# A change to a kernel

A Trainium2 kernel in raw Bass. Each change is traced through the code before it is run; then its result is given, and at the end why.

## The inputs

From the reference program:

~~~python
kernel_name = 'mk_prb_d1_jaxref_r8_6bd542'
~~~

The reference program's inputs, by name, type and shape:

~~~text
L0_attn_x: float32 [8, 512, 128]
L0_attn_delta: float32 [128, 2, 1]
L0_attn_alpha: float32 [128, 2, 1]
L0_attn_beta: float32 [128, 2, 1]
L0_attn_gamma: float32 [128, 2]
L0_attn_omega: float32 [128]
L0_ffn_Wg: float32 [4, 128, 4]
L0_ffn_bg: float32 [4, 4]
L0_ffn_W1: float32 [4, 128, 512]
L0_ffn_b1: float32 [4, 512]
L0_ffn_W2: float32 [4, 512, 128]
L0_ffn_b2: float32 [4, 128]
~~~

## The kernel

This version passes the check below.

~~~python
from contextlib import ExitStack
import concourse.bass as bass
from concourse import mybir
F32 = mybir.dt.float32
F32R = mybir.dt.float32r
ALU = mybir.AluOpType
ACT = mybir.ActivationFunctionType
AX_X = mybir.AxisListType.X
def ema_and_routed_ffn_kernel(nc, x, delta, alpha, beta, gamma, omega, Wg, bg, W1, b1, W2, b2, out):
    B, T, H = x.shape
    R, _, E = Wg.shape
    F = W1.shape[2]
    N = delta.shape[1]
    P = 128
    FC = F // P
    STEPS = E * FC
    TILES = T // P
    NTILES = B * TILES
    PAIRS = B // 2
    SLOTS = B * R
    LAG = 3
    ZR = 4
    YR = 2
    TR = 4
    CH = B * T // (SLOTS // 2)
    HALVES = T // CH
    LN_EPS = 1e-05
    EMA_SCALE = (1.0 / N) ** 0.5
    ROWS = E * FC + E + 1
    assert H == P and T == 512 and SLOTS % 2 == 0 and HALVES == 2 and STEPS == 16
    HI_ON_DVE = (3, 7, 11, 15)
    HI_ON_ACT = [j for j in range(STEPS) if j not in HI_ON_DVE]
    x_v = x.rearrange("b (t p) h -> b p t h", p=P)
    out_v = out.rearrange("b (t p) h -> b p t h", p=P)
    with ExitStack() as ctx:
        def sb(name, shape, dt=F32):
            return ctx.enter_context(nc.sbuf_tensor(name, shape, dt))
        def sem(name):
            return ctx.enter_context(nc.semaphore(name))
        x_tok = sb("x_tok", [P, NTILES, H])
        xn_T = sb("xn_T", [P, B * T])
        state = sb("state", [P, B * T])
        attn_T = sb("attn_T", [P, B * T])
        xn_tok = attn_T[:].rearrange("p (b t h) -> p b t h", b=B, t=TILES)
        w1_raw = sb("w1_raw", [P, E, F])
        w2_raw = sb("w2_raw", [P, E, FC, H])
        w1_hi = sb("w1_hi", [P, E, F], F32R)
        w1_lo = sb("w1_lo", [P, E, F], F32R)
        w2_hi = sb("w2_hi", [P, E, FC, H], F32R)
        w2_lo = sb("w2_lo", [P, E, FC, H], F32R)
        wg_raw = sb("wg_raw", [P, R, E])
        wg_split = sb("wg_split", [P, R, 2, E], F32R)
        bg_bc = sb("bg_bc", [P, R, E])
        rows = sb("rows", [ROWS, P])
        cols = sb("cols", [P, ROWS])
        cur_hi = sb("cur_hi", [P, 2, T], F32R)
        cur_lo = sb("cur_lo", [P, 2, T], F32R)
        h_hi = sb("h_hi", [P, ZR, T], F32R)
        h_lo = sb("h_lo", [P, ZR, T], F32R)
        lg = sb("lg", [P, TILES, E])
        top1 = sb("top1", [P, TILES])
        beats = sb("beats", [P, TILES, E, E])
        ties = sb("ties", [P, TILES, E, E])
        rank = sb("rank", [P, TILES, E])
        half_sel = sb("half_sel", [P, TILES, E])
        below = sb("below", [P, TILES, E])
        below_sel = sb("below_sel", [P, TILES, E])
        gap = sb("gap", [P, TILES])
        gate_arg = sb("gate_arg", [P, TILES, E])
        gate_tanh = sb("gate_tanh", [P, TILES, E])
        gate_w = sb("gate_w", [P, TILES, E])
        gate_hi = sb("gate_hi", [P, TILES, E], F32R)
        gate_split = sb("gate_split", [P, TILES, 2, E])
        gate_T = sb("gate_T", [2 * E, T], F32R)
        gate_bc = sb("gate_bc", [P, 2, E, T])
        weighted = sb("weighted", [P, TR, T])
        ident = sb("ident", [P, P])
        lower = sb("lower", [P, E, E])
        pick_f32 = sb("pick_f32", [2 * E, E, P])
        pick = sb("pick", [2 * E, E, P], F32R)
        bn = sb("bn", [P, NTILES, 6])
        mv = sb("mv", [P, NTILES, 2])
        var_eps = sb("var_eps", [P, NTILES])
        std = sb("std", [P, NTILES])
        rstd = sb("rstd", [P, NTILES])
        ema_in = sb("ema_in", [P, 4, N])
        ema_e = sb("ema_e", [P, 2, N])
        ema_s = sb("ema_s", [P, 2, N])
        ema_pa = sb("ema_pa", [P, N])
        ema_q = sb("ema_q", [P, N])
        ema_c = sb("ema_c", [P, 3, N])
        omega_half = sb("omega_half", [P, 1])
        q_tab = sb("q_tab", [P, N, T])
        zeros = sb("zeros", [P, T])
        ema = sb("ema", [P, N, 1 + CH])
        pre = sb("pre", [P, CH])
        pre_tanh = sb("pre_tanh", [P, CH])
        warm = sb("warm", [P, 1])
        z = ctx.enter_context(nc.psum_tensor("z", [P, ZR, T], F32))
        y = ctx.enter_context(nc.psum_tensor("y", [P, YR, T], F32))
        misc = ctx.enter_context(nc.psum_tensor("misc", [P, 2, T], F32))
        b1_col = cols[:, 0:E * FC]
        b2_col = cols[:, E * FC:E * FC + E]
        omega_col = cols[:, E * FC + E:ROWS]
        x_in = [sem(f"x_in{b}") for b in range(B)]
        w1_in = [sem(f"w1_in{e}") for e in range(E)]
        w2_in = [sem(f"w2_in{e}") for e in range(E)]
        rows_in = sem("rows_in")
        small_in = sem("small_in")
        out_done = sem("out_done")
        consts = sem("consts")
        pick_ready = sem("pick_ready")
        stats = sem("stats")
        std_ready = sem("std_ready")
        rstd_ready = sem("rstd_ready")
        xn_ready = sem("xn_ready")
        xnT_psum = sem("xnT_psum")
        xnT_ready = sem("xnT_ready")
        state_ready = sem("state_ready")
        cols_psum = sem("cols_psum")
        cols_ready = sem("cols_ready")
        w_hi = sem("w_hi")
        w_lo = sem("w_lo")
        wg_ready = sem("wg_ready")
        ema_exp = sem("ema_exp")
        ema_chain = sem("ema_chain")
        q_ready = sem("q_ready")
        z_full = sem("z_full")
        gelu_done = sem("gelu_done")
        hi_act = sem("hi_act")
        hi_dve = sem("hi_dve")
        lo_done = sem("lo_done")
        y_full = sem("y_full")
        combined = sem("combined")
        added = sem("added")
        cur_hi_ready = sem("cur_hi_ready")
        cur_ready = sem("cur_ready")
        lg_psum = sem("lg_psum")
        gate_step = sem("gate_step")
        gap_done = sem("gap_done")
        tanh_done = sem("tanh_done")
        gate_ready = sem("gate_ready")
        gateT_psum = sem("gateT_psum")
        gateT_ready = sem("gateT_ready")
        bc_psum = sem("bc_psum")
        bc_ready = sem("bc_ready")
        ema_step = sem("ema_step")
        pre_tanh_done = sem("pre_tanh_done")
        final_T = sem("final_T")
        final_psum = sem("final_psum")
        final_ready = sem("final_ready")
        GATE_STEPS = 12
        EMA_STEPS = 7
        def wait(eng, s, value):
            if not isinstance(value, int) or value > 0:
                eng.wait_ge(s, value)
        def block_of(k, parity):
            turn = (k - parity) // 2
            return 2 * (turn // R) + parity, turn % R
        def tokens(b, size=T):
            return bass.ds(b * size, size)
        def run_slots(eng, slot):
            slot(0, 0, first=True)
            with eng.Fori(0, SLOTS // 2 - 1) as i:
                slot(2 * i + 1, 1)
                slot(2 * i + 2, 0)
            slot(SLOTS - 1, 1, last=True)
        block = ctx.enter_context(nc.Block())
        @block.sync
        def _(sp):
            for b in range(B):
                sp.dma_start(x_tok[:, b * TILES:(b + 1) * TILES, :], x_v[b]).then_inc(x_in[b], 16)
            for e in range(E):
                sp.dma_start(w2_raw[:, e], W2[e].rearrange("(c p) h -> p c h", p=P)).then_inc(w2_in[e], 16)
            for b in range(B):
                sp.wait_ge(final_ready, b + 1)
                sp.dma_start(out_v[b], x_tok[:, b * TILES:(b + 1) * TILES, :]).then_inc(out_done, 16)
            sp.wait_ge(out_done, 16 * B)
        @block.gpsimd
        def _(pool):
            start_reg = pool.alloc_register("start_reg")
            pool.memset(ident[:], 0.0).then_inc(consts, 1)
            pool.wait_ge(consts, 1)
            pool.affine_select(out=ident[:], in_=ident[:], compare_op=ALU.not_equal, fill=1.0, base=0,
                               pattern=[[-1, P]], channel_multiplier=1).then_inc(consts, 1)
            pool.memset(lower[:], 0.0).then_inc(consts, 1)
            pool.wait_ge(consts, 3)
            pool.affine_select(out=lower[:], in_=lower[:], compare_op=ALU.is_ge, fill=1.0, base=0,
                               pattern=[[-1, E], [1, E]], channel_multiplier=0).then_inc(consts, 1)
            pool.memset(pick_f32[:], 0.0).then_inc(consts, 1)
            pool.wait_ge(consts, 5)
            pool.affine_select(out=pick_f32[:], in_=pick_f32[:], compare_op=ALU.not_equal, fill=1.0, base=0,
                               pattern=[[-1, E], [0, P]], channel_multiplier=1).then_inc(consts, 1)
            pool.wait_ge(consts, 6)
            pool.affine_select(out=pick_f32[:], in_=pick_f32[:], compare_op=ALU.not_equal, fill=1.0, base=-E,
                               pattern=[[-1, E], [0, P]], channel_multiplier=1).then_inc(consts, 1)
            pool.memset(zeros[:], 0.0).then_inc(consts, 1)
            pool.memset(ema[:, :, 0:1], 0.0).then_inc(consts, 1)
            def tokens_after_wait(b):
                if isinstance(b, int):
                    return tokens(b)
                pool.reg_mov(start_reg, b * T)
                return bass.ds(pool.snap(start_reg, min_val=0, max_val=(B - 1) * T), T)
            def split_state(k, b, parity):
                pool.wait_ge(cur_hi_ready, k + 1)
                at = tokens_after_wait(b)
                pool.tensor_tensor(cur_lo[:, parity, :], state[:, at],
                                   cur_hi[:, parity, :].bitcast(F32), ALU.subtract).then_inc(cur_ready, 1)
            for b in range(B):
                pool.wait_ge(xnT_ready, b + 1)
                pool.tensor_copy(state[:, tokens(b)], xn_T[:, tokens(b)]).then_inc(state_ready, 1)
                if b == 0:
                    split_state(0, 0, 0)
            for e in range(E):
                pool.wait_ge(w_hi, 2 * e + 1)
                pool.tensor_tensor(w1_lo[:, e], w1_raw[:, e], w1_hi[:, e].bitcast(F32),
                                   ALU.subtract).then_inc(w_lo, 1)
                pool.wait_ge(w_hi, 2 * e + 2)
                pool.tensor_tensor(w2_lo[:, e], w2_raw[:, e], w2_hi[:, e].bitcast(F32),
                                   ALU.subtract).then_inc(w_lo, 1)
            pool.wait_ge(q_ready, 1)
            pool.wait_ge(consts, 8)
            for n in range(N):
                pool.tensor_scalar(q_tab[:, n, :], zeros[:], ema_q[:, n:n + 1], None, ALU.add).then_inc(consts, 1)
            pool.wait_ge(consts, 9 + N)
            pool.memset(q_tab[:, :, 0:1], 0.0).then_inc(q_ready, 1)
            def slot(k, parity, first=False, last=False):
                b, _ = block_of(k, parity)
                if not first:
                    prev, _ = block_of(k - 1, 1 - parity)
                    pool.wait_ge(combined, E * k)
                    pool.wait_ge(added, E * k - 1)
                    at = tokens_after_wait(prev)
                    pool.tensor_tensor(state[:, at], state[:, at], weighted[:, E - 1, :],
                                       ALU.add).then_inc(added, 1)
                if not last:
                    nxt, _ = block_of(k + 1, 1 - parity)
                    split_state(k + 1, nxt, 1 - parity)
                for e in range(E - 1):
                    pool.wait_ge(combined, E * k + e + 1)
                    wait(pool, added, E * k + e)
                    at = tokens_after_wait(b)
                    pool.tensor_tensor(state[:, at], state[:, at], weighted[:, e, :],
                                       ALU.add).then_inc(added, 1)
            run_slots(pool, slot)
            pool.wait_ge(combined, E * SLOTS)
            pool.wait_ge(added, E * SLOTS - 1)
            pool.tensor_tensor(state[:, tokens(B - 1)], state[:, tokens(B - 1)], weighted[:, E - 1, :],
                               ALU.add).then_inc(added, 1)
        @block.scalar
        def _(act):
            for b, v in enumerate((delta, alpha)):
                act.dma_start(ema_in[:, b, :], v.rearrange("d n o -> d (n o)")).then_inc(small_in, 16)
            act.dma_start(w1_raw[:, 0], W1[0]).then_inc(w1_in[0], 16)
            act.dma_start(rows[0:E * FC, :], b1.rearrange("e (c p) -> (e c) p", p=P)).then_inc(rows_in, 16)
            act.dma_start(rows[E * FC:E * FC + E, :], b2).then_inc(rows_in, 16)
            act.dma_start(rows[E * FC + E:ROWS, :], omega.rearrange("(o p) -> o p", o=1)).then_inc(rows_in, 16)
            act.dma_start(wg_raw[:], Wg.rearrange("r h e -> h r e")).then_inc(small_in, 16)
            act.dma_start(bg_bc[:].rearrange("p r e -> p (r e)"),
                          bg.rearrange("r e -> (r e)").partition_broadcast(P)).then_inc(small_in, 16)
            act.dma_start(ema_in[:, 2, :], beta.rearrange("d n o -> d (n o)")).then_inc(small_in, 16)
            act.dma_start(ema_in[:, 3, :], gamma).then_inc(small_in, 16)
            for e in range(1, E):
                act.dma_start(w1_raw[:, e], W1[e]).then_inc(w1_in[e], 16)
            act.wait_ge(small_in, 16 * 6)
            nc.scalar.activation(ema_e[:], ema_in[:, 0:2, :], ACT.Exp, scale=-1.0).then_inc(ema_exp, 1)
            for b in range(B):
                act.wait_ge(stats, 3 * b + 3)
                nc.scalar.activation(std[:, b * TILES:(b + 1) * TILES], var_eps[:, b * TILES:(b + 1) * TILES],
                                     ACT.Sqrt).then_inc(std_ready, 1)
            act.wait_ge(consts, 2)
            nc.scalar.activation(warm[:], ident[:, 0:1], ACT.Gelu_apprx_tanh)
            def split_state_hi(k, b, parity):
                nc.scalar.copy(cur_hi[:, parity, :], state[:, tokens(b)]).then_inc(cur_hi_ready, 1)
            act.wait_ge(cols_psum, 1)
            nc.scalar.copy(cols[:], misc[:, 1, 0:ROWS]).then_inc(cols_ready, 1)
            for b in range(B):
                act.wait_ge(xnT_psum, b + 1)
                nc.scalar.copy(xn_T[:, tokens(b)], misc[:, 0, :] if b % 2 == 0 else y[:, 0, :]).then_inc(xnT_ready, 1)
                if b == 0:
                    act.wait_ge(state_ready, 1)
                    split_state_hi(0, 0, 0)
                    for e in range(E):
                        act.wait_ge(w1_in[e], 16)
                        nc.scalar.copy(w1_hi[:, e], w1_raw[:, e]).then_inc(w_hi, 1)
                        act.wait_ge(w2_in[e], 16)
                        nc.scalar.copy(w2_hi[:, e], w2_raw[:, e]).then_inc(w_hi, 1)
            act.wait_ge(consts, 7)
            nc.scalar.copy(pick[:], pick_f32[:]).then_inc(pick_ready, 1)
            def gate_tanh_of(k):
                act.wait_ge(gate_step, GATE_STEPS * (k + 1))
                nc.scalar.activation(gate_tanh[:], gate_arg[:], ACT.Tanh).then_inc(tanh_done, 1)
            def gate_T_copy(k):
                act.wait_ge(gateT_psum, k + 1)
                wait(act, bc_psum, E * k)
                nc.scalar.copy(gate_T[:], misc[0:2 * E, 1, :]).then_inc(gateT_ready, 1)
            gate_tanh_of(0)
            gate_T_copy(0)
            def slot(k, parity, first=False, last=False):
                for j in range(0, STEPS, 2):
                    for i in (j, j + 1):
                        act.wait_ge(z_full, STEPS * k + i + 1)
                        nc.scalar.activation(z[:, i % ZR, :], z[:, i % ZR, :], ACT.Gelu_apprx_tanh,
                                             bias=b1_col[:, i:i + 1]).then_inc(gelu_done, 1)
                    for i in (j, j + 1):
                        if i in HI_ON_ACT:
                            act.wait_ge(gelu_done, STEPS * k + i + 1)
                            nc.scalar.copy(h_hi[:, i % ZR, :], z[:, i % ZR, :]).then_inc(hi_act, 1)
                    if j < E:
                        for e in (j, j + 1):
                            act.wait_ge(bc_psum, E * k + e + 1)
                            if not first and e == 0:
                                act.wait_ge(combined, E * (k - 1))
                            nc.scalar.copy(gate_bc[:, parity, e, :], misc[:, e % 2, :]).then_inc(bc_ready, 1)
                    if j == 4 and not last:
                        nxt, _ = block_of(k + 1, 1 - parity)
                        if first:
                            act.wait_ge(state_ready, 2)
                        else:
                            act.wait_ge(added, E * k)
                            act.wait_ge(z_full, STEPS * k)
                        split_state_hi(k + 1, nxt, 1 - parity)
                    if j == 8 and parity == 1:
                        c = (k - 1) // 2
                        act.wait_ge(ema_step, EMA_STEPS * (c + 1) - 1)
                        nc.scalar.activation(pre_tanh[:], pre[:], ACT.Tanh).then_inc(pre_tanh_done, 1)
                    if j == 12 and not last:
                        gate_tanh_of(k + 1)
                if not last:
                    gate_T_copy(k + 1)
            run_slots(act, slot)
        @block.vector
        def _(dve):
            def ln_stats(b):
                t0 = b * TILES
                dve.wait_ge(x_in[b], 16)
                for t in range(t0, t0 + TILES):
                    ins = dve.bn_stats(bn[:, t, :], x_tok[:, t, :])
                ins.then_inc(stats, 1)
                dve.wait_ge(stats, 3 * b + 1)
                for t in range(t0, t0 + TILES):
                    ins = dve.bn_aggr(mv[:, t, :], bn[:, t, :])
                ins.then_inc(stats, 1)
                dve.wait_ge(stats, 3 * b + 2)
                dve.tensor_scalar(var_eps[:, t0:t0 + TILES], mv[:, t0:t0 + TILES, 1], LN_EPS, None,
                                  ALU.add).then_inc(stats, 1)
            def ln_apply(b):
                t0 = b * TILES
                dve.wait_ge(std_ready, b + 1)
                dve.reciprocal(rstd[:, t0:t0 + TILES], std[:, t0:t0 + TILES]).then_inc(rstd_ready, 1)
                dve.wait_ge(rstd_ready, b + 1)
                for t in range(TILES):
                    ins = dve.tensor_scalar(xn_tok[:, b, t, :], x_tok[:, t0 + t, :], mv[:, t0 + t, 0:1],
                                            rstd[:, t0 + t:t0 + t + 1], ALU.subtract, ALU.mult)
                ins.then_inc(xn_ready, 1)
            ln_stats(0)
            ln_stats(1)
            ln_apply(0)
            for b in range(2, B):
                ln_stats(b)
                ln_apply(b - 1)
            ln_apply(B - 1)
            dve.wait_ge(small_in, 16 * 6)
            dve.tensor_copy(wg_split[:, :, 0, :], wg_raw[:]).then_inc(wg_ready, 1)
            dve.wait_ge(wg_ready, 1)
            dve.tensor_tensor(wg_split[:, :, 1, :], wg_raw[:], wg_split[:, :, 0, :].bitcast(F32),
                              ALU.subtract).then_inc(wg_ready, 1)
            dve.wait_ge(ema_exp, 1)
            dve.tensor_scalar(ema_s[:], ema_e[:], 1.0, None, ALU.add).then_inc(ema_chain, 1)
            dve.wait_ge(ema_chain, 1)
            dve.reciprocal(ema_e[:], ema_s[:]).then_inc(ema_chain, 1)
            dve.wait_ge(ema_chain, 2)
            dve.tensor_tensor(ema_pa[:], ema_e[:, 0, :], ema_e[:, 1, :], ALU.mult).then_inc(ema_chain, 1)
            dve.wait_ge(ema_chain, 3)
            dve.tensor_scalar(ema_q[:], ema_pa[:], -1.0, 1.0, ALU.mult, ALU.add).then_inc(q_ready, 1)
            dve.tensor_tensor(ema_c[:, 0, :], ema_e[:, 0, :], ema_in[:, 2, :], ALU.mult).then_inc(ema_chain, 1)
            dve.tensor_scalar(ema_c[:, 1, :], ema_in[:, 3, :], EMA_SCALE, 0.5, ALU.mult,
                              ALU.mult).then_inc(ema_chain, 1)
            dve.wait_ge(ema_chain, 5)
            dve.tensor_tensor(ema_c[:, 2, :], ema_c[:, 0, :], ema_c[:, 1, :], ALU.mult).then_inc(ema_chain, 1)
            dve.wait_ge(cols_ready, 1)
            dve.tensor_scalar(omega_half[:], omega_col, 0.5, None, ALU.mult).then_inc(ema_chain, 1)
            def gate_ops(k, rnd):
                g0 = GATE_STEPS * k
                def logits_a():
                    dve.wait_ge(lg_psum, k + 1)
                    bias = bg_bc[:, bass.ds(rnd, 1), :].broadcast_to([P, TILES, E])
                    dve.tensor_tensor(lg[:], lg_ps[:, :, 0, :], bias, ALU.add).then_inc(gate_step, 1)
                def logits_b():
                    dve.wait_ge(gate_step, g0 + 1)
                    dve.tensor_tensor(lg[:], lg_ps[:, :, 1, :], lg[:], ALU.add).then_inc(gate_step, 1)
                def top():
                    dve.wait_ge(gate_step, g0 + 2)
                    dve.tensor_reduce(top1[:], lg[:], AX_X, ALU.max).then_inc(gate_step, 1)
                def rank_beats():
                    other = lg[:].unsqueeze(2).broadcast_to([P, TILES, E, E])
                    mine = lg[:].unsqueeze(3).broadcast_to([P, TILES, E, E])
                    dve.tensor_tensor(beats[:], other, mine, ALU.is_gt).then_inc(gate_step, 1)
                def rank_ties():
                    other = lg[:].unsqueeze(2).broadcast_to([P, TILES, E, E])
                    mine = lg[:].unsqueeze(3).broadcast_to([P, TILES, E, E])
                    dve.tensor_tensor(ties[:], other, mine, ALU.is_equal).then_inc(gate_step, 1)
                def rank_low_ties():
                    dve.wait_ge(gate_step, g0 + 5)
                    dve.tensor_tensor(ties[:], ties[:], lower[:].unsqueeze(1).broadcast_to([P, TILES, E, E]),
                                      ALU.mult).then_inc(gate_step, 1)
                def rank_all():
                    dve.wait_ge(gate_step, g0 + 6)
                    dve.tensor_tensor(beats[:], beats[:], ties[:], ALU.add).then_inc(gate_step, 1)
                def ranks():
                    dve.wait_ge(gate_step, g0 + 7)
                    dve.tensor_reduce(rank[:], beats[:], AX_X, ALU.add).then_inc(gate_step, 1)
                def distance():
                    dve.tensor_tensor(below[:], lg[:], top1[:].unsqueeze(2).broadcast_to([P, TILES, E]),
                                      ALU.subtract).then_inc(gate_step, 1)
                def selected():
                    dve.wait_ge(gate_step, g0 + 9)
                    dve.tensor_scalar(half_sel[:], rank[:], 2.0, 0.5, ALU.is_lt, ALU.mult).then_inc(gate_step, 1)
                    dve.wait_ge(gate_step, g0 + 10)
                    dve.tensor_tensor(below_sel[:], below[:], half_sel[:], ALU.mult).then_inc(gate_step, 1)
                def softmax_arg():
                    dve.wait_ge(gate_step, g0 + 11)
                    dve.tensor_reduce(gap[:], below_sel[:], AX_X, ALU.add).then_inc(gap_done, 1)
                    dve.wait_ge(gap_done, k + 1)
                    dve.tensor_tensor(gate_arg[:], below[:], gap[:].unsqueeze(2).broadcast_to([P, TILES, E]),
                                      ALU.subtract).then_inc(gate_step, 1)
                return [[logits_a, logits_b], [top, rank_beats], [rank_ties, rank_low_ties], [rank_all, ranks],
                        [distance, selected], [softmax_arg]]
            def gate_weights(k):
                dve.wait_ge(tanh_done, k + 1)
                dve.scalar_tensor_tensor(out=gate_w[:], in0=gate_tanh[:], scalar=1.0, in1=half_sel[:],
                                         op0=ALU.add, op1=ALU.mult).then_inc(gate_ready, 1)
                dve.wait_ge(gate_ready, 4 * k + 1)
                dve.tensor_copy(gate_hi[:], gate_w[:]).then_inc(gate_ready, 1)
                dve.wait_ge(gate_ready, 4 * k + 2)
                dve.tensor_copy(gate_split[:, :, 0, :], gate_hi[:].bitcast(F32)).then_inc(gate_ready, 1)
                dve.tensor_tensor(gate_split[:, :, 1, :], gate_w[:], gate_hi[:].bitcast(F32),
                                  ALU.subtract).then_inc(gate_ready, 1)
            lg_ps = misc[:, 1, 0:TILES * 2 * E].rearrange("p (t s e) -> p t s e", t=TILES, s=2)
            for ops in gate_ops(0, 0):
                for op in ops:
                    op()
            gate_weights(0)
            def combine(k, e, parity):
                dve.wait_ge(y_full, E * k + e + 1)
                dve.wait_ge(bc_ready, E * k + e + 1)
                wait(dve, added, E * k + e + 1 - TR)
                dve.scalar_tensor_tensor(out=weighted[:, e, :], in0=y[:, e % YR, :], scalar=b2_col[:, e:e + 1],
                                         in1=gate_bc[:, parity, e, :], op0=ALU.add,
                                         op1=ALU.mult).then_inc(combined, 1)
            def attention(c):
                s0 = EMA_STEPS * c
                chunk = tokens(c, CH)
                half = tokens(c % HALVES, CH)
                def scan(n):
                    def op():
                        dve.wait_ge(q_ready, 2)
                        wait(dve, ema_step, s0)
                        dve.tensor_tensor_scan(ema[:, n, 1:1 + CH], q_tab[:, n, half], xn_T[:, chunk],
                                               ema[:, n, 0:1], ALU.mult, ALU.add).then_inc(ema_step, 1)
                    return op
                def residual():
                    dve.tensor_scalar(pre[:], xn_T[:, chunk], omega_half[:], None, ALU.mult).then_inc(ema_step, 1)
                def carry():
                    dve.wait_ge(ema_step, s0 + 2)
                    dve.tensor_copy(ema[:, :, 0:1], ema[:, :, CH:CH + 1]).then_inc(ema_step, 1)
                def mix(n):
                    def op():
                        dve.wait_ge(ema_step, s0 + 4 + n)
                        dve.scalar_tensor_tensor(out=pre[:], in0=ema[:, n, 1:1 + CH], scalar=ema_c[:, 2, n:n + 1],
                                                 in1=pre[:], op0=ALU.mult, op1=ALU.add).then_inc(ema_step, 1)
                    return op
                def silu():
                    dve.wait_ge(pre_tanh_done, c + 1)
                    dve.scalar_tensor_tensor(out=attn_T[:, chunk], in0=pre_tanh[:], scalar=1.0, in1=pre[:],
                                             op0=ALU.add, op1=ALU.mult).then_inc(ema_step, 1)
                return [[scan(0)], [scan(1)], [residual, carry], [mix(0)], [mix(1)], [silu]]
            def slot(k, parity, first=False, last=False):
                extra = {}
                if not last:
                    nxt, rnd = block_of(k + 1, 1 - parity)
                    for n, ops in enumerate(gate_ops(k + 1, rnd)):
                        extra.setdefault(7 + n, []).extend(ops)
                    extra.setdefault(14, []).append(lambda: gate_weights(k + 1))
                if parity == 1:
                    for j, ops in zip((2, 3, 4, 6, 7, 15), attention((k - 1) // 2)):
                        extra.setdefault(j, []).extend(ops)
                for j in range(STEPS):
                    if j in HI_ON_DVE:
                        dve.wait_ge(gelu_done, STEPS * k + j + 1)
                        dve.tensor_copy(h_hi[:, j % ZR, :], z[:, j % ZR, :]).then_inc(hi_dve, 1)
                        n = HI_ON_DVE.index(j)
                        dve.wait_ge(hi_dve, len(HI_ON_DVE) * k + n + 1)
                    else:
                        dve.wait_ge(hi_act, len(HI_ON_ACT) * k + HI_ON_ACT.index(j) + 1)
                    dve.tensor_tensor(h_lo[:, j % ZR, :], z[:, j % ZR, :], h_hi[:, j % ZR, :].bitcast(F32),
                                      ALU.subtract).then_inc(lo_done, 1)
                    if j == 1 and not first:
                        combine(k - 1, E - 1, 1 - parity)
                    if j % FC == 1 and j > FC:
                        combine(k, j // FC - 1, parity)
                    for op in extra.get(j, []):
                        op()
            def final_add(b):
                dve.wait_ge(final_psum, b + 1)
                xs = x_tok[:, b * TILES:(b + 1) * TILES, :].rearrange("p t h -> p (t h)")
                dve.tensor_tensor(xs, z[:, b % ZR, :], xs, ALU.add).then_inc(final_ready, 1)
            run_slots(dve, slot)
            combine(SLOTS - 1, E - 1, 1)
            for b in range(B):
                if b >= B - 2:
                    dve.wait_ge(added, E * (SLOTS - (B - 1 - b)))
                dve.wait_ge(ema_step, EMA_STEPS * SLOTS // 2)
                dve.tensor_tensor(state[:, tokens(b)], state[:, tokens(b)], attn_T[:, tokens(b)],
                                  ALU.add).then_inc(final_T, 1)
                if b >= 1:
                    final_add(b - 1)
            final_add(B - 1)
        @block.tensor
        def _(pe):
            pe.wait_ge(consts, 2)
            pe.wait_ge(rows_in, 48)
            pe.transpose(misc[:, 1, 0:ROWS], rows[:], ident[0:ROWS, 0:ROWS]).then_inc(cols_psum, 1)
            for b in range(B):
                pe.wait_ge(xn_ready, b + 1)
                if b >= 2:
                    pe.wait_ge(xnT_ready, b - 1)
                bank = misc[:, 0, :] if b % 2 == 0 else y[:, 0, :]
                for t in range(TILES):
                    ins = pe.transpose(bank[:, t * P:(t + 1) * P], xn_tok[:, b, t, :], ident[:])
                ins.then_inc(xnT_psum, 1)
            def logits(k, rnd, parity):
                pe.wait_ge(cur_ready, k + 1)
                if isinstance(k, int) and k == 0:
                    pe.wait_ge(wg_ready, 2)
                    pe.wait_ge(cols_ready, 1)
                else:
                    pe.wait_ge(bc_ready, E * k)
                for t in range(TILES):
                    w = wg_split[:, bass.ds(rnd, 1), :, :].rearrange("p r s e -> p (r s e)")
                    dst = misc[:, 1, t * 2 * E:(t + 1) * 2 * E]
                    pe.matmul(dst, cur_hi[:, parity, t * P:(t + 1) * P], w, start=True, stop=False)
                    ins = pe.matmul(dst, cur_lo[:, parity, t * P:(t + 1) * P], w, start=False, stop=True)
                ins.then_inc(lg_psum, 1)
            def gate_transpose(k):
                pe.wait_ge(gate_ready, 4 * (k + 1))
                for t in range(TILES):
                    ins = pe.transpose(misc[0:2 * E, 1, t * P:(t + 1) * P],
                                       gate_split[:, t, :, :].rearrange("p s e -> p (s e)"), ident[:])
                ins.then_inc(gateT_psum, 1)
            def broadcast(k, e):
                if e == 0:
                    pe.wait_ge(gateT_ready, k + 1)
                wait(pe, bc_ready, E * k + e - 1)
                pe.matmul(misc[:, e % 2, :], pick[:, e, :], gate_T[:], start=True, stop=True).then_inc(bc_psum, 1)
            def up(j, parity):
                e, c = divmod(j, FC)
                hi, lo = (w[:, e, c * P:(c + 1) * P] for w in (w1_hi, w1_lo))
                dst = z[:, j % ZR, :]
                pe.matmul(dst, hi, cur_hi[:, parity, :], start=True, stop=False)
                pe.matmul(dst, hi, cur_lo[:, parity, :], start=False, stop=False)
                pe.matmul(dst, lo, cur_hi[:, parity, :], start=False, stop=True).then_inc(z_full, 1)
            def down(k, j):
                e, c = divmod(j, FC)
                pe.wait_ge(lo_done, STEPS * k + j + 1)
                if c == 0:
                    wait(pe, combined, E * k + e + 1 - YR)
                hi, lo = (w[:, e, c, :] for w in (w2_hi, w2_lo))
                dst = y[:, e % YR, :]
                pe.matmul(dst, hi, h_hi[:, j % ZR, :], start=(c == 0), stop=False)
                pe.matmul(dst, hi, h_lo[:, j % ZR, :], start=False, stop=False)
                ins = pe.matmul(dst, lo, h_hi[:, j % ZR, :], start=False, stop=(c == FC - 1))
                if c == FC - 1:
                    ins.then_inc(y_full, 1)
            logits(0, 0, 0)
            gate_transpose(0)
            pe.wait_ge(pick_ready, 1)
            pe.wait_ge(xnT_ready, B)
            pe.wait_ge(w_lo, 2 * E)
            for j in range(LAG):
                up(j, 0)
            def slot(k, parity, first=False, last=False):
                for j in range(STEPS):
                    if j + LAG < STEPS:
                        up(j + LAG, parity)
                    elif not last:
                        up(j + LAG - STEPS, 1 - parity)
                    down(k, j)
                    if j < E:
                        broadcast(k, j)
                    if j == 7 and not last:
                        logits(k + 1, block_of(k + 1, 1 - parity)[1], 1 - parity)
                if not last:
                    gate_transpose(k + 1)
            run_slots(pe, slot)
            for b in range(B):
                pe.wait_ge(final_T, b + 1)
                if b >= ZR:
                    pe.wait_ge(final_ready, b - ZR + 1)
                for t in range(TILES):
                    ins = pe.transpose(z[:, b % ZR, t * P:(t + 1) * P],
                                       state[:, b * T + t * P:b * T + (t + 1) * P], ident[:])
                ins.then_inc(final_psum, 1)
_INS = ['L0_attn_x', 'L0_attn_delta', 'L0_attn_alpha', 'L0_attn_beta', 'L0_attn_gamma', 'L0_attn_omega',
        'L0_ffn_Wg', 'L0_ffn_bg', 'L0_ffn_W1', 'L0_ffn_b1', 'L0_ffn_W2', 'L0_ffn_b2']
_OUTS = [((8, 512, 128), 'float32')]
def kernel(**inputs):
    import numpy as _np
    import concourse.bacc as _bacc
    from concourse import mybir as _mybir
    from concourse.bass_utils import run_bass_kernel_spmd as _run
    nc = _bacc.Bacc("TRN2", target_bir_lowering=False, num_devices=1)
    arrays, args = {}, []
    for name in _INS:
        a = _np.ascontiguousarray(inputs[name])
        arrays[f"in_{name}_dram"] = a
        args.append(nc.dram_tensor(f"in_{name}_dram", a.shape, _mybir.dt.from_np(a.dtype), kind="ExternalInput").ap())
    for i, (shape, dtype) in enumerate(_OUTS):
        dt = _mybir.dt.from_np(_np.dtype(dtype))
        args.append(nc.dram_tensor(f"out_{i}_dram", shape, dt, kind="ExternalOutput").ap())
    ema_and_routed_ffn_kernel(nc, *args)
    r = _run(nc, [arrays], core_ids=[0])
    got = tuple(r.results[0][f"out_{i}_dram"] for i in range(len(_OUTS)))
    return got[0]
~~~

## The check

Each version is built for the chip and then run in the instruction-level simulator with its race detector on. The run must end, and the outputs must be finite and agree with the reference within bounds. A version can fail by a data race, a semaphore race, a deadlock, NaN or inf, wrong values, a read of memory that it has not written, or a refusal by the build. The simulator fills memory that was never written with NaN and refuses most reads of bytes that still belong to an earlier tile. The race detector takes semaphore waits and drains, with what follows from them, as order. Queue order serves between TensorE's matmuls and transposes, except in the row-tile case below; on another engine it does not order a compute instruction's write after an earlier compute instruction's read, whatever the distance. It also counts as data races, when nothing orders them, two engines on one PSUM bank and 32-partition quadrant, reads included; two matmuls from different row tiles of one tiling mode into one bank and quadrant; and two Pool instructions in which different Q7 cores both read or both write the same 16 partitions, the cores being counted from each operand's start partition. A wait on an engine's compute instruction covers its earlier compute instructions. Most reads of SBUF or PSUM bytes last written under another tensor's name are refused, padding included.

## Change 1, to the kernel above

~~~diff
--- before.py
+++ after.py
@@ -195,7 +195,6 @@
             pool.affine_select(out=pick_f32[:], in_=pick_f32[:], compare_op=ALU.not_equal, fill=1.0, base=-E,
                                pattern=[[-1, E], [0, P]], channel_multiplier=1).then_inc(consts, 1)
             pool.memset(zeros[:], 0.0).then_inc(consts, 1)
-            pool.memset(ema[:, :, 0:1], 0.0).then_inc(consts, 1)
             def tokens_after_wait(b):
                 if isinstance(b, int):
                     return tokens(b)
@@ -222,7 +221,7 @@
             pool.wait_ge(consts, 8)
             for n in range(N):
                 pool.tensor_scalar(q_tab[:, n, :], zeros[:], ema_q[:, n:n + 1], None, ALU.add).then_inc(consts, 1)
-            pool.wait_ge(consts, 9 + N)
+            pool.wait_ge(consts, 8 + N)
             pool.memset(q_tab[:, :, 0:1], 0.0).then_inc(q_ready, 1)
             def slot(k, parity, first=False, last=False):
                 b, _ = block_of(k, parity)
@@ -309,8 +308,6 @@
                     if j < E:
                         for e in (j, j + 1):
                             act.wait_ge(bc_psum, E * k + e + 1)
-                            if not first and e == 0:
-                                act.wait_ge(combined, E * (k - 1))
                             nc.scalar.copy(gate_bc[:, parity, e, :], misc[:, e % 2, :]).then_inc(bc_ready, 1)
                     if j == 4 and not last:
                         nxt, _ = block_of(k + 1, 1 - parity)
@@ -322,7 +319,7 @@
                         split_state_hi(k + 1, nxt, 1 - parity)
                     if j == 8 and parity == 1:
                         c = (k - 1) // 2
-                        act.wait_ge(ema_step, EMA_STEPS * (c + 1) - 1)
+                        act.wait_ge(ema_step, EMA_STEPS * (c + 1))
                         nc.scalar.activation(pre_tanh[:], pre[:], ACT.Tanh).then_inc(pre_tanh_done, 1)
                     if j == 12 and not last:
                         gate_tanh_of(k + 1)
@@ -444,18 +441,20 @@
             def combine(k, e, parity):
                 dve.wait_ge(y_full, E * k + e + 1)
                 dve.wait_ge(bc_ready, E * k + e + 1)
-                wait(dve, added, E * k + e + 1 - TR)
+                if e < E - 1:
+                    wait(dve, added, E * k + e + 1 - TR)
                 dve.scalar_tensor_tensor(out=weighted[:, e, :], in0=y[:, e % YR, :], scalar=b2_col[:, e:e + 1],
                                          in1=gate_bc[:, parity, e, :], op0=ALU.add,
                                          op1=ALU.mult).then_inc(combined, 1)
+            dve.memset(ema[:, :, 0:1], 0.0).then_inc(ema_step, 1)
             def attention(c):
-                s0 = EMA_STEPS * c
+                s0 = EMA_STEPS * c + 1
                 chunk = tokens(c, CH)
                 half = tokens(c % HALVES, CH)
                 def scan(n):
                     def op():
                         dve.wait_ge(q_ready, 2)
-                        wait(dve, ema_step, s0)
+                        dve.wait_ge(ema_step, s0)
                         dve.tensor_tensor_scan(ema[:, n, 1:1 + CH], q_tab[:, n, half], xn_T[:, chunk],
                                                ema[:, n, 0:1], ALU.mult, ALU.add).then_inc(ema_step, 1)
                     return op
@@ -510,7 +509,7 @@
             for b in range(B):
                 if b >= B - 2:
                     dve.wait_ge(added, E * (SLOTS - (B - 1 - b)))
-                dve.wait_ge(ema_step, EMA_STEPS * SLOTS // 2)
+                dve.wait_ge(ema_step, EMA_STEPS * SLOTS // 2 + 1)
                 dve.tensor_tensor(state[:, tokens(b)], state[:, tokens(b)], attn_T[:, tokens(b)],
                                   ALU.add).then_inc(final_T, 1)
                 if b >= 1:
~~~

### Trace

1. The diff, hunk by hunk.
 - Pool: the memset of `ema[:, :, 0:1]` goes, and with it one `consts` increment.
 - Pool: the wait before the `q_tab` column memset goes from `9 + N` to `8 + N`.
 - ScalarE: the wait `combined >= E*(k-1)` before the copy into `gate_bc[:, parity, 0, :]` goes.
 - ScalarE: the wait before `pre_tanh` goes from `EMA_STEPS*(c+1)-1` to `EMA_STEPS*(c+1)`.
 - VectorE `combine`: the wait on `added` remains only for `e < E - 1`. It guards `weighted[:, e, :]`.
 - VectorE: a memset of `ema[:, :, 0:1]` now increments `ema_step`; `s0` becomes `7*c + 1`; the scan uses a plain `wait_ge`.
 - VectorE tail: the `ema_step` wait grows by 1.

2. Sizes. B=8, T=512, H=128. `HALVES == 2` gives CH=256, so SLOTS/2 = 4096/256 = 16, SLOTS=32 and R=4. `weighted` has TR=4 rows indexed by e, STEPS=16, and the waits use `E*k + e + 1 - TR`; these fit E=4, FC=4. `EMA_STEPS = 7` against scan(0), scan(1), residual, carry, mix(0), mix(1), silu gives N=2.

3. `consts`. Pool increments: ident memset 1, its select 2, lower memset 3, its select 4, pick memset 5, selects 6 and 7, zeros 8. `pool.wait_ge(consts, 8)` now covers zeros exactly. The two `tensor_scalar` instructions bring it to 10, and `8 + N` is 10, so the memset of `q_tab[:, :, 0:1]` follows both. ScalarE waits for 2 and 7, TensorE for 2; neither number moved. Correct.

4. The new `ema` memset. It is emitted on VectorE after `gate_weights(0)` and before any slot. It is fp32 in SBUF, legal for that engine. The first reader is scan(n) of c=0 in slot 1: `dve.wait_ge(ema_step, s0)` with s0=1 is met only by the memset. The bytes are written under the name `ema` before that read.

5. `ema_step` counts. For c=0: memset 1, scans 2 and 3, residual 4, carry 5, mixes 6 and 7, silu 8.
 - Carry waits s0+2 = 3, which covers both scans.
 - mix(0) waits s0+4 = 5, covering residual and carry; mix(1) waits 6, covering mix(0).
 - ScalarE waits 7*(0+1) = 7, covering mix(1). Silu waits on `pre_tanh_done`, so no cycle arises.
 - For c=7: s0 = 50, scans wait 50, which is the silu of c=6; ScalarE waits 56 = 50+6, mix(1).
 - For c=15: s0 = 106, silu gives 113. The tail waits 7*32//2 + 1 = 113.
 All increments come from VectorE, in order, so no wait can be met by a different engine's increment. The renumbering closes.

6. Removed `combined` wait on ScalarE. Can `gate_bc[:, parity, 0, :]` be overwritten while combine(k-2, e) still reads that parity? The copy at slot k, j=0 follows `act.wait_ge(z_full, STEPS*k + 2)`. That increment belongs to `up(1, ...)`, issued by TensorE in slot k-1 at j=14, after down(k-1, 12). That down has `wait(pe, combined, E*(k-1) + 3 + 1 - 2)` = E*(k-1)+2, beyond the E*(k-1) that was removed. For k=2: combined >= 6, and slot 0's combines end at 4. For k=31: combined >= 122 against the needed 120. Slots 0 and 1 have no earlier reader. The chain VectorE → TensorE → ScalarE carries the order, so this removal is covered.

7. Removed `added` wait for e=3. Pool's add numbers: (k, e) for e<3 is 4k+e+1, and (k-1, 3), done at the start of slot k, is 4k. combine(k, 3) overwrites `weighted[:, 3, :]`, whose previous reader is the add numbered 4k; the removed wait was exactly 4k. Does another chain carry it?

8. First trips and the loop. combine(0, 3) has no earlier reader. Take combine(1, 3), issued in slot 2 at j=1; the reader is add 4. In slot 1, ScalarE at j=4 does `act.wait_ge(added, E * k)` = 4 before `split_state_hi(2)`. Pool's split_state(2) waits `cur_hi_ready` 3 and increments `cur_ready` to 3. TensorE's logits(2) at j=7 of slot 1 waits `cur_ready` 3, then down(1, 15) increments `y_full` to 8, for which combine(1, 3) waits. Ordered. A middle trip, k=15: ScalarE waits added 60, then `cur_ready` 17, then `y_full` 64. k=30: ScalarE in slot 30 waits added 120, TensorE waits `cur_ready` 32, and combine(30, 3) waits `y_full` 124. Ordered too. For all of these the removed wait was redundant.

9. The last trip, k=31. The call `combine(SLOTS - 1, E - 1, 1)` follows `run_slots(dve, slot)`. The previous reader is add 124, the (30, 3) add at the start of Pool's slot 31. The chain of step 8 needs the code under `not last`: ScalarE's `if j == 4 and not last`, Pool's `if not last: ... split_state`, TensorE's `if j == 7 and not last: logits`. All three are absent in slot 31.

10. What else could order add 124 before that write?
 - VectorE's own waits on `added` in slot 31: at j=1 combine(30, 3) now has none; combine(31, 0), (31, 1), (31, 2) wait 121, 122, 123. None reaches 124.
 - `y_full` 128: down(31, 15) waits `lo_done` and, at c=0, `combined` 126. Those come from VectorE.
 - `bc_ready` 128: ScalarE copies behind `bc_psum`, which sits behind `gateT_ready` and `gate_ready`; these are from VectorE, TensorE and ScalarE only.
 - `z_full`, `gelu_done`, `hi_act`, `ema_step`, `pre_tanh_done`: no Pool increment after slot 30.
 - The last Pool signal observed is `cur_ready` 32 from split_state(31), issued in Pool's slot 30 after add 120 and before adds 121 to 123; it does not cover 124.
 - The wait `added >= 124` for b=6 and 128 for b=7 come after the combine in VectorE's order.
 The added 123 wait covers the add before 124 only. So nothing orders Pool's read of `weighted[:, 3, :]` in add 124 with VectorE's write of it in combine(31, 3).

11. In time, add 124 starts soon after combine(30, 3) at j=1 of slot 31, and the write comes some fourteen steps later, so values probably stay right. The check, however, counts between two engines only semaphore waits and drains and what follows from them as order. The Trainium skill's overview ("Trainium Architecture — The Big Picture") states that engines run in parallel and synchronise only through semaphores; distance is not order.

12. Weighing. The `consts` and `ema_step` renumberings agree, the new memset is waited for, and the `gate_bc` removal is covered through TensorE. Nothing can deadlock, since waits were only removed or shifted with their increments. The single fault is the write-after-read on `weighted[:, 3, :]` at the final combine. It is unordered on every schedule, between VectorE and Pool, so a data race report is the forecast.

Verdict before the run: it fails with a data race (chance of passing: 5 in 100).

### Result

The version failed with a data race.

~~~text
RaceCondition: Single-core race (core 0)
WRITE(weighted) without proper synchronization with prior op READ(weighted) which is Pool instruction #188, but this WRITE is only synchronized with Pool instructions through #187.
Prior Instruction I-314 :  PL TensorTensor wait:S[added]>=123 out=[dt.float32@state_set+3072:[[4096, 128], [1, 512]]] in=[dt.float32@state_set+3072:[[4096, 128], [1, 512]], dt.float32@weighted_set+1536:[[2048, 128], [1, 512]]] op=AluOpType.add  update:S[added]++1
Current Instruction I-1558 : DVE TensorScalarPtr wait:S[bc_ready]>=128 out=[dt.float32@weighted_set+1536:[[2048, 128], [1, 512]]] in=[dt.float32@y_set+512:[[1024, 128], [1, 512]], dt.float32@cols_set+19:[[21, 128], [1, 1]], dt.float32@gate_bc_set+3584:[[4096, 128], [1, 512]]] op0=AluOpType.add reverse0=False op1=AluOpType.mult reverse1=False apply_transpose=False is_tensor_scalar_addr=False is_scalar_tensor_tensor=True is_tensor_tensor_scan=False negate_second_output=False  update:S[combined]++1
~~~

## Trying a fix

Step 9 found it, and step 10 ruled out other chains. Pool #188, I-314, reads `weighted[:, 3, :]`; its wait `added>=123` makes it add 124. I-1558, waiting `bc_ready>=128`, is combine(31, 3). VectorE needs `added >= 124` only there, so one wait before that call suffices.

~~~diff
--- before.py
+++ after.py
@@ -506,4 +506,5 @@
                 dve.tensor_tensor(xs, z[:, b % ZR, :], xs, ALU.add).then_inc(final_ready, 1)
             run_slots(dve, slot)
+            dve.wait_ge(added, E * (SLOTS - 1))
             combine(SLOTS - 1, E - 1, 1)
             for b in range(B):
~~~

The new wait asks for 4*31 = 124, the increment of the very add that reads the row. Pool issues that add once `combined` reaches 124 and `added` 123, both reached without combine(31, 3), so no cycle arises. Earlier e=3 combines stay ordered through `cur_ready` and `y_full`, and `gate_bc` through `z_full`. The remaining risk is a second fault that the first report hid in the tail, where the waits look complete. Chance of passing: 95 in 100.

The patched version passed the check.

The patch passed and cures the fault: VectorE now waits for the add that reads the row before overwriting it, with no order beyond that; the patched version was not run on a chip. It gives up the change's dropped wait for the last combine only. "VectorE needs `added >= 124` only there" is too wide: the tail also waits for 124 at b=6. The other hunks passed together; none was tested alone.

## Why change 1 failed

The rule is the check's: between two engines, only semaphore waits and drains, with what follows from them, are order. The Trainium skill's big-picture page calls unsynchronised concurrent access to the same memory a real hazard. Before the change, `wait(dve, added, E * k + e + 1 - TR)` protected the row in every slot, the last included. In VectorE's order the write comes about fourteen steps after the signal that releases the read, but nothing makes it wait for the read, so damage on a chip is possible; no version was run on one.

The trace in hindsight. The forecast was right. Steps 8, 9 and 10 decided it, and their conclusions hold. One clause of step 10 is false: `cur_ready` 32 is not the last Pool signal observed, since combine(31, 2) waits for `added >= 123`, as the same step lists. That signal does not cover add 124 either. The patched version keeps the change's other edits, so it bears out steps 3, 5 and 6 for the simulator: the `consts` and `ema_step` counts and the removed `combined` wait. It also bears out step 8, since the loop's `e = 3` combines still have no `added` wait. Step 11's "values probably stay right" is an estimate, not run.

To carry over. When a wait is dropped because a longer chain through other engines implies it, check that chain in the peeled last slot, where code under `not last` that carried it is missing.
